# A change to a kernel

A Trainium2 kernel in raw Bass. Each change is traced through the code before it is run; then its result is given, and at the end why.

## The inputs

From the reference program:

~~~python
kernel_name = 'mk_metaformer_d1_conv_nchw512_r4_e4b340'
~~~

The reference program's inputs, by name, type and shape:

~~~text
x: float32 [16, 128, 32, 32]
L0_conv_Wq: float32 [8, 128, 16]
L0_conv_Wk: float32 [8, 128, 16]
L0_conv_Wv: float32 [8, 128, 16]
L0_conv_Wproj: float32 [128, 128]
L0_conv_bproj: float32 [128]
L0_ffn_w_gating: float32 [128, 16]
L0_ffn_w1: float32 [16, 128, 512]
L0_ffn_w2: float32 [16, 512, 128]
~~~

## The kernel

This version passes the check below. Parts that the changes do not touch are left out, as marked.

~~~python
from contextlib import ExitStack
import concourse.bass as bass
from concourse import mybir
FP32 = mybir.dt.float32
F32R = mybir.dt.float32r
BF16 = mybir.dt.bfloat16
I32 = mybir.dt.int32
ALU = mybir.AluOpType
ACT = mybir.ActivationFunctionType
AX = mybir.AxisListType
P = 128
B, C, T = 16, 128, 1024
# ... lines 13 to 15 left out
TB = T // P
HALF = T // 2
SCALE = 1.0 / float(D) ** 0.5
# ... lines 19 to 41 left out
E = 16
HID = 512
HC = HID // P
CAP = T * 2 * 2 // E
GATE_EPS = 1e-9
REG = B * T + P
ROWW = C + 4
SKIP = 1 << 20
BLOCKS = 2 * B * T // P + E
# ... lines 51 to 63 stand in the diff
def wait(eng, sem, value):
    if isinstance(value, int) and value <= 0:
        return
    eng.wait_ge(sem, value)
# ... lines 68 to 75 left out
def metaformer(nc, x, wq, wk, wv, wproj, bproj, wgate, w1, w2, out):
    ctx = ExitStack()
    with ctx:
        def sb(name, shape, dt=FP32):
            return ctx.enter_context(nc.sbuf_tensor("sb_" + name, shape, dt))
        def sem(name):
            return ctx.enter_context(nc.semaphore(name))
        x_v = x.rearrange("b c h w -> b c (h w)")
        out_v = out.rearrange("b c h w -> b c (h w)")
        sorted_rows = nc.dram_tensor("sorted_rows", (E * REG + P, ROWW), FP32, kind="Internal").ap()
        expert_out = nc.dram_tensor("expert_out", (2 * B * T, C), FP32, kind="Internal").ap()
        w2_dram = nc.dram_tensor("w2_dram", (E, HID, C), FP32, kind="Internal").ap()
        table_dram = nc.dram_tensor("table_dram", (2, 3 * P), I32, kind="Internal").ap()
# ... lines 89 to 95 stand in the diff
        qs, ks = stacks[:, 0], stacks[:, 1]
        w2_all = arena_b[:, :].bitcast(FP32).rearrange("p (e c d) -> p e c d", e=E, c=HC)
        arena_c = sb("arena_c", [P, 4 * T + 2 * T])
        parts = arena_c[:, 0:4 * T].rearrange("p (o l t) -> p o l t", o=2, l=2)
        parts_r = arena_c[:, 0:4 * T].bitcast(F32R).rearrange("p (o l t) -> p o l t", o=2, l=2)
        att = arena_c[:, 4 * T:5 * T]
        o_n = arena_c[:, 5 * T:6 * T].rearrange("p (s n d) -> p s n d", s=2, n=HALF // 32)
# ... lines 103 to 107 left out
        w1_blk = cut(WR * HID).rearrange("p (s h) -> p s h", s=WR)
        w2_blk = cut(WR * HID).rearrange("p (s h) -> p s h", s=WR)
        hid = cut(2 * HID).rearrange("p (s h) -> p s h", s=2)
        x1_all = sb("x1_all", [P, B, T])
        x_in = sb("x_in", [P, T])
        xt = sb("xt", [P, TB, P])
        res = sb("res", [P, T])
# ... lines 115 to 117 left out
        rows_i = rows[:, :, :, :].rearrange("p k j w -> p (k j w)").bitcast(I32).rearrange(
# ... lines 119 to 125 left out
        blk_y = arena_d[:, XR * ROWW:XR * ROWW + WR * P].rearrange("p (s d) -> p s d", s=WR)
        blk_xt = arena_d[:, XR * ROWW + WR * P:XR * ROWW + (WR + 2) * P].rearrange("p (s d) -> p s d", s=2)
        blk_dest = arena_d[:, XR * ROWW + (WR + 2) * P:XR * ROWW + (WR + 2) * P + WR].bitcast(I32)
# ... lines 129 to 148 left out
        before = counts[:, 0:TB * 3 * E].rearrange("p (j m e) -> p j m e", j=TB, m=3)
        totals = counts[:, TB * 3 * E:].rearrange("p (m e) -> p m e", m=3)
        small = sb("small", [P, 12, TB])
        kept_n = sb("kept_n", [P, E])
# ... lines 153 to 164 stand in the diff
        ident_b = sb("ident_b", [P, P], BF16)
        ones_b = sb("ones_b", [P, P], BF16)
        tri_b = sb("tri_b", [P, P], BF16)
        mean_m = tok[:, 0, :]
        neg_half = sb("neg_half", [P, TB])
        e_rev = sb("e_rev", [P, TB, E])
        reg_base = sb("reg_base", [P, E])
        part_no = sb("part_no", [P, 1])
        blk_no = sb("blk_no", [P, 3])
        ones_e = sb("ones_e", [P, E])
        iota_i = tok[:, 1:3, :].rearrange("p j c -> p (j c)").bitcast(I32)
# ... lines 176 to 182 left out
        banks = ctx.enter_context(nc.psum_tensor("banks", [P, 8, HALF], FP32))
        ps_score, ps_max = banks[:, 0:RING], banks[:, RING:2 * RING]
        ps_pv, misc = banks[:, 6], banks[:, 7]
        def misc_of(b):
            return banks[:, 4] if b == B - 1 else misc
# ... lines 188 to 204 stand in the diff
        setup_v = sem("setup_v")
        weights_in = sem("weights_in")
        wg_mean = sem("wg_mean")
        x_loaded = sem("x_loaded")
# ... lines 209 to 217 left out
        stacked = [[sem(f"stacked{g}_{l}") for l in range(LAYERS)] for g in range(G)]
# ... lines 219 to 250 left out
        route_b = sem("route_b")
        routed_parts = sem("routed_parts")
        dest_next = sem("dest_next")
        early_counted = sem("early_counted")
# ... lines 255 to 268 left out
        hid_psum = sem("hid_psum")
        hid_done = sem("hid_done")
        y_psum = sem("y_psum")
        dest_copied = sem("dest_copied")
# ... lines 273 to 279 stand in the diff
        out_stored = [sem(f"out_stored{s}") for s in range(2)]
        gp_passed = sem("gp_passed")
        sp_passed = sem("sp_passed")
        dve_passed = sem("dve_passed")
# ... lines 284 to 290 left out
        def _(sp):
# ... lines 292 to 326 left out
            sp.dma_start(bias[:, :], bproj.rearrange("(a c) -> a c", a=1).to_broadcast([P, C])).then_inc(weights_in, 16)
# ... lines 328 to 365 left out
            def load_w1(q):
                es = slice(QUARTER * q, QUARTER * (q + 1))
                sp.wait_ge(pv_done, 32 * (B - 1) + 29 + q)
                sp.dma_start(w1_all[:, es, :], w1_rows[:, es, :]).then_inc(w1_loaded, 16)
            sp.wait_ge(w2_copied_out, 16)
# ... lines 371 to 387 stand in the diff
            load_w1(3)
            sp.wait_ge(setup, SETUP)
            sp.dma_start(sorted_rows[E * REG:E * REG + P, :], pad_row[:, :]).then_inc(pads_written, 16)
            pad_regs = [sp.alloc_register(f"pad{e}") for e in range(E // 2)]
            def pad_half(half):
                sp.reg_load(pad_regs, pad_place[0:1, half * E // 2:(half + 1) * E // 2])
                for reg in pad_regs:
                    row = sp.snap(reg, min_val=0, max_val=E * REG)
                    sp.dma_start(sorted_rows[bass.ds(row, P), :], pad_row[:, :]).then_inc(pads_written, 16)
            sp.wait_ge(tab_in, 16)
            sp.wait_ge(scattered, 256 * EARLY)
            def load_block(r, s, table):
                i = XR * r + s
                row = sp.value_load(table[0:1, 1, i:i + 1] if isinstance(i, int) else table[0:1, 1, bass.ds(i, 1)],
                                    min_val=0, max_val=E * REG)
                wait_apart(sp, sp_passed, y_scaled, i - XR + 1)
# ... lines 404 to 428 stand in the diff
            with sp.Fori(LOAD_ROUND, EARLY_ROUND) as r:
                for s in range(XR):
                    load_block(r, s, tables[1])
            for r in range(EARLY_ROUND, ROUNDS):
# ... lines 433 to 460 stand in the diff
            def step(inst):
                nonlocal n
                n += 1
                inst.then_inc(setup, 1)
            def eye(view, pattern, cm, base_, op, fill):
                gp.wait_ge(setup, n)
                step(nc.gpsimd.affine_select(out=view, in_=view, compare_op=op, fill=fill, base=base_,
# ... lines 468 to 481 left out
            gp.wait_ge(setup, n)
            step(nc.gpsimd.memset(pad_row[:, C:C + 1].bitcast(I32), SKIP))
            at_i = 0
            gp.wait_ge(setup, n)
            for pattern, start, cm, num in (
                ([[0, TB], [-1, E]], E, 0, TB * E), ([[REG, E]], 0, 0, E),
                ([[P, TB], [B * T, 2]], 0, 1, TB * 2), ([[0, 1]], 0, 1, 1), ([[1, 3]], 0, 3, 3),
            ):
                step(nc.gpsimd.iota(iota_i[:, at_i:at_i + num], pattern=pattern, base=start, channel_multiplier=cm))
                at_i += num
            assert n == SETUP, n
            gp.wait_ge(setup, n)
            nc.gpsimd.memset(stacks_f[SIDE + 32:2 * SIDE, 0, :, :, :], 0.0).then_inc(key_rows, 1)
            nc.gpsimd.memset(stacks_f[SIDE + 32:2 * SIDE, 1, :, :, :], 1.0).then_inc(key_rows, 1)
            gp.wait_ge(key_rows, KEY_ROWS)
            def ln_factors(b, which, eps, stats_done, done):
                wait_apart(gp, gp_passed, stats_done, 16 * (b + 1))
                nc.gpsimd.tensor_scalar(ln_var[:, which, :], mean_var[:, which, :, 1], 1.0, eps,
                                        ALU.mult, ALU.add).then_inc(done, 1)
                nc.gpsimd.tensor_scalar(neg_mean[:, which, :], mean_var[:, which, :, 0], -1.0, 0.0,
                                        ALU.mult, ALU.add).then_inc(done, 1)
                wait_apart(gp, gp_passed, done, 3 * b + 2)
                nc.gpsimd.tensor_tensor(out=rstd[:, which, :], in0=ln_var[:, which, :], in1=neg_half[:, :],
                                        op=ALU.pow).then_inc(done, 1)
                wait_apart(gp, gp_passed, done, 3 * b + 3)
            def normalise_x(b):
                ln_factors(b, 0, LN1_EPS, ln1_stats, ln1_scale)
                for j in range(TB):
                    nc.gpsimd.tensor_scalar(xt[:, j, :], xt[:, j, :], neg_mean[:, 0, j:j + 1], rstd[:, 0, j:j + 1],
                                            ALU.add, ALU.mult).then_inc(xt_normed, 1)
            def split_qk(b, i):
                o, half = i // 2, i % 2
                cols = slice(half * HALF, (half + 1) * HALF)
                wait_apart(gp, gp_passed, qk_copied, 4 * b + i + 1)
                nc.gpsimd.tensor_scalar(parts_r[:, o, 0, cols], parts[:, o, 1, cols], 1.0, 0.0, ALU.mult,
                                        ALU.add).then_inc(qk_parts, 1)
                wait_apart(gp, gp_passed, qk_parts, 8 * b + 2 * i + 1)
                nc.gpsimd.tensor_tensor(out=parts_r[:, o, 1, cols], in0=parts[:, o, 1, cols],
                                        in1=parts[:, o, 0, cols], op=ALU.subtract).then_inc(qk_parts, 1)
            def place_v(b, g):
                wait_apart(gp, gp_passed, v_copied, 2 * (b + 1))
                wait_apart(gp, gp_passed, pv_done, 32 * b - 32 + 16 * (g + 1))
                nc.gpsimd.tensor_scalar(v_pad[:, :, HG * g:HG * g + HG, 0:D], v_st[:, :, HG * g:HG * g + HG, :],
                                        1.0, 0.0, ALU.mult, ALU.add).then_inc(v_placed, 1)
            def add_bias(b):
                wait_apart(gp, gp_passed, res_loaded, 16 * (b + 1))
                r3 = res[:, :].rearrange("p (j c) -> p j c", j=TB)
                nc.gpsimd.tensor_tensor(out=r3, in0=r3, in1=bias[:, :].unsqueeze(1).to_broadcast([P, TB, C]),
                                        op=ALU.add).then_inc(res_ready, 1)
            def normalise_tokens(b):
                ln_factors(b, 1, LN2_EPS, ln2_stats, ln2_scale)
                wait_apart(gp, gp_passed, scattered, 256 * b)
                for j in range(TB):
                    yield
                    nc.gpsimd.tensor_scalar(rows[:, 0, j, 0:C], tok[:, j, :], neg_mean[:, 1, j:j + 1],
                                            rstd[:, 1, j:j + 1], ALU.add, ALU.mult).then_inc(rows_normed, 1)
            def fold(out, tile, op, step, after):
                n, src = E // 2, tile
                while n:
                    dst = folds[:, :, 0:n] if n > 1 else out.unsqueeze(2)
# ... lines 542 to 547 left out
            def place_rows(b):
                count = [0]
                def step(inst):
                    inst.then_inc(route_b, 1)
                    count[0] += 1
                def after():
                    wait_apart(gp, gp_passed, route_b, ROUTE_B * b + count[0])
                def over(t):
                    return t.unsqueeze(1).to_broadcast([P, TB, E])
                m1, m2, m2s = (masks[:, :, i, :] for i in range(3))
                wait_apart(gp, gp_passed, cs_taken, b + 1)
                wait_apart(gp, gp_passed, route_a, ROUTE_A * (b + 1))
                step(nc.gpsimd.tensor_tensor(out=tmp[:, :, :], in0=before[:, :, 0, :], in1=m1, op=ALU.mult))
                yield
                after()
                yield from fold(small[:, 8, :], tmp, ALU.add, step, after)
                yield
                after()
                step(nc.gpsimd.tensor_scalar(kept_n[:, :], totals[:, 0, :], float(CAP), None, ALU.min))
                yield
                after()
                step(nc.gpsimd.tensor_tensor(out=tmp2[:, :, :], in0=before[:, :, 1, :], in1=over(kept_n[:, :]),
                                             op=ALU.add))
                yield
                after()
                step(nc.gpsimd.tensor_tensor(out=tmp2[:, :, :], in0=tmp2[:, :, :], in1=m2, op=ALU.mult))
                yield
                after()
                yield from fold(small[:, 9, :], tmp2, ALU.add, step, after)
                yield
                after()
                wait_apart(gp, gp_passed, scattered, 256 * b)
                for k in range(2):
                    step(nc.gpsimd.tensor_scalar(small[:, 8 + k, :], small[:, 8 + k, :], float(CAP), None, ALU.is_lt))
                    yield
                    after()
                    step(nc.gpsimd.tensor_tensor(out=small[:, 10 + k, :], in0=small[:, 3 + k, :], in1=small[:, 7, :],
                                                 op=ALU.mult))
                    yield
                    after()
                    nc.gpsimd.tensor_tensor(out=rows[:, k, :, C + 1], in0=small[:, 10 + k, :],
                                            in1=small[:, 8 + k, :], op=ALU.mult).then_inc(routed_parts, 1)
                    nc.gpsimd.tensor_copy(rows_i[:, k, :, C], dest_f[:, :, k]).then_inc(routed_parts, 1)
                step(nc.gpsimd.tensor_tensor(out=base2[:, :], in0=base[:, :], in1=totals[:, 0, :], op=ALU.add))
                yield
                after()
                for k, mask, start in ((0, m1, base), (1, m2s, base2)):
                    step(nc.gpsimd.tensor_tensor(out=tmp[:, :, :], in0=before[:, :, 2 * k, :], in1=over(start[:, :]),
                                                 op=ALU.add))
                    yield
                    after()
                    step(nc.gpsimd.tensor_tensor(out=tmp[:, :, :], in0=tmp[:, :, :], in1=mask, op=ALU.mult))
                    yield
                    after()
                    yield from fold(small[:, 8 + k, :], tmp, ALU.add, step, after)
                    yield
                    after()
                step(nc.gpsimd.tensor_tensor(out=base[:, :], in0=base2[:, :], in1=totals[:, 2, :], op=ALU.add))
                yield
                after()
                wait_apart(gp, gp_passed, routed_parts, 4 * (b + 1))
                nc.gpsimd.tensor_scalar(dest_f[:, :, :], dest_f[:, :, :], float(T), None,
                                        ALU.add).then_inc(dest_next, 1)
# ... lines 611 to 619 stand in the diff
                    wait(gp, routed, b + 1)
                    wait(gp, rows_copied, 2 * (b + 1))
                if unit is not None:
                    wait(gp, scores_ready, unit)
                nc.gpsimd.indirect_dma_start(
                    out=sorted_rows[:, :], out_offset=bass.IndirectOffsetOnAxis(ap=place[:, k, j:j + 1], axis=0),
                    in_=rows[:, k, j, :], in_offset=None).then_inc(scattered, 16)
            gp.wait_ge(weights_in, WEIGHTS)
            normalise_x(0)
            place_v(0, 0)
            def batch(b, first, last):
# ... lines 631 to 641 left out
                if not first:
                    for _ in normalise_tokens(b - 1):
# ... lines 644 to 646 left out
                        split_qk(b + 1, i)
                    place_v(b + 1, 0)
                add_bias(b)
                if not first:
# ... lines 651 to 657 stand in the diff
                batch(b, b == 0, b == B - 1)
            def scatter_y(r, s):
                wait_apart(gp, gp_passed, y_scaled, XR * r + s + 1)
                wait_apart(gp, gp_passed, dest_copied, XR * r + s + 1)
                nc.gpsimd.indirect_dma_start(
                    out=expert_out[:, :], out_offset=bass.IndirectOffsetOnAxis(ap=blk_dest[:, s % WR:s % WR + 1], axis=0),
                    in_=blk_y[:, s % WR, :], in_offset=None, bounds_check=2 * B * T - 1,
                    oob_is_err=False).then_inc(y_stored[s % WR], 16)
# ... lines 666 to 675 left out
            with gp.Fori(15, BLOCKS // XR) as r:
# ... lines 677 to 679 left out
        def _(act):
# ... lines 681 to 781 left out
            def scale_y(r, s):
                i = XR * r + s
                wait(act, y_stored[s % WR], 16 * (XR // WR * r + s // WR))
                wait(act, y_psum, i + 1)
                nc.scalar.activation(blk_y[:, s % WR, :], ps_o[s % WR], ACT.Copy,
# ... lines 787 to 802 left out
            with act.Fori(7, ROUNDS - 1) as r:
# ... lines 804 to 807 left out
            for s in range(XR):
                if s < XR - 1:
                    copy_block(ROUNDS - 1, s + 1)
                block_relu(ROUNDS - 1, s)
                scale_y(ROUNDS - 1, s - 1)
            scale_y(ROUNDS - 1, XR - 1)
        @block.vector
        def _(dve):
            def take_max(b, m):
# ... lines 817 to 820 left out
                nc.vector.tensor_reduce(out=m_red[:, s % 2, at:at + 1], in_=ps_max[:, m % SLOTS % RING, :], axis=AX.X,
                                        op=ALU.max).then_inc(max_taken, 1)
            def row_maxima(b, s):
# ... lines 824 to 826 left out
                nc.vector.tensor_reduce(out=m_neg[:, s % 2, :],
                                        in_=m_red[:, s % 2, :].rearrange("p (n s) -> p n s", s=2),
                                        axis=AX.X, op=ALU.max, negate=True).then_inc(m_ready, 1)
            def split_m(b, s, step):
# ... lines 831 to 837 left out
                if step == 1:
                    nc.vector.tensor_tensor(out=m_parts[:, :, :, 1, :], in0=neg, in1=m_parts_f[:, :, :, 0, :],
                                            op=ALU.subtract).then_inc(m_split, 1)
            def divide(b, s, step):
# ... lines 842 to 849 left out
                if step == 2:
                    nc.vector.tensor_tensor(out=o_n[:, half, :, D * g:D * (g + 1)], in0=o_t[:, :, 0:D],
                                            in1=o_rec[:, :].unsqueeze(2).to_broadcast([P, HALF // 32, D]),
                                            op=ALU.mult).then_inc(norm_steps, 1)
# ... lines 854 to 865 left out
            def add_residual(b, half):
                cols = slice(half * HALF, (half + 1) * HALF)
                wait(dve, pj_psum, 2 * b + half + 1)
                wait(dve, res_ready, b + 1)
                nc.vector.tensor_tensor(out=x1[:, cols], in0=misc_of(b)[:, :], in1=res[:, cols],
                                        op=ALU.add).then_inc(x1_ready, 1)
            def wide(t, n=E):
                return t.unsqueeze(2).to_broadcast([P, TB, n])
            def choose(b):
# ... lines 875 to 878 left out
                def after():
                    wait(dve, route_a, ROUTE_A * b + count[0])
# ... lines 881 to 883 left out
                nc.vector.tensor_tensor(out=gat[:, :, :], in0=misc_of(b)[:, 0:TB * E].rearrange("p (j e) -> p j e", j=TB),
                                        in1=wide(rstd[:, 1, :]), op=ALU.mult).then_inc(lg_taken, 1)
                wait(dve, lg_taken, b + 1)
                step(nc.vector.tensor_reduce(out=small[:, 0, :], in_=gat[:, :, :], axis=AX.X, op=ALU.max))
                after()
                nc.vector.tensor_tensor(out=gat[:, :, :], in0=gat[:, :, :], in1=wide(small[:, 0, :]),
                                        op=ALU.subtract).then_inc(gate_shifted, 1)
            def choose_experts(b):
# ... lines 892 to 895 left out
                def after():
                    wait(dve, route_a, ROUTE_A * b + count[0])
                m1, m2, m2s = (masks[:, :, i, :] for i in range(3))
                wait(dve, gate_exp, b + 1)
                step(nc.vector.tensor_reduce(out=small[:, 1, :], in_=tmp[:, :, :], axis=AX.X, op=ALU.add))
# ... lines 901 to 905 left out
                step(nc.vector.tensor_tensor(out=gat[:, :, :], in0=tmp[:, :, :], in1=wide(small[:, 2, :]), op=ALU.mult))
                yield
                after()
                for i, mask in ((0, m1), (1, m2)):
                    step(nc.vector.tensor_reduce(out=small[:, 3 + i, :], in_=gat[:, :, :], axis=AX.X, op=ALU.max))
# ... lines 911 to 916 left out
                    step(nc.vector.tensor_tensor(out=tmp[:, :, :], in0=tmp[:, :, :], in1=e_rev[:, :, :], op=ALU.mult))
                    yield
                    after()
                    step(nc.vector.tensor_reduce(out=small[:, 5, :], in_=tmp[:, :, :], axis=AX.X, op=ALU.max))
# ... lines 921 to 926 left out
                    if i == 0:
                        step(nc.vector.tensor_scalar(tmp[:, :, :], mask, -1.0, 1.0, ALU.mult, ALU.add))
                        yield
                        after()
                        step(nc.vector.tensor_tensor(out=gat[:, :, :], in0=gat[:, :, :], in1=tmp[:, :, :],
                                                     op=ALU.mult))
# ... lines 933 to 937 left out
                step(nc.vector.tensor_tensor(out=small[:, 6, :], in0=m1[:, :, 0], in1=m2[:, :, 0], op=ALU.mult))
                yield
                after()
                step(nc.vector.tensor_tensor(out=m2s[:, :, 0], in0=m2[:, :, 0], in1=small[:, 6, :], op=ALU.subtract))
                yield
                after()
                step(nc.vector.tensor_tensor(out=m2s[:, :, 1], in0=m2[:, :, 1], in1=small[:, 6, :], op=ALU.add))
# ... lines 945 to 948 left out
                step(nc.vector.tensor_tensor(out=small[:, 7, :], in0=small[:, 3, :], in1=small[:, 4, :], op=ALU.add))
                yield
                after()
                step(nc.vector.tensor_scalar(small[:, 7, :], small[:, 7, :], GATE_EPS, None, ALU.add))
                yield
                after()
                step(nc.vector.reciprocal(small[:, 7, :], small[:, 7, :]))
                yield
# ... lines 957 to 991 stand in the diff
                yield
                after()
                tab(nc.vector.tensor_single_scalar(blk_n[:, :], blk_n[:, :], 7, op=ALU.logical_shift_right))
                yield
                after()
                tab(nc.vector.memset(begins, 0.0))
                yield
                after()
# ... lines 1000 to 1009 stand in the diff
                yield
                after()
                tab(nc.vector.tensor_tensor_scan(out=ends, data0=ones_3, data1=number, initial=0.0,
# ... lines 1013 to 1035 stand in the diff
                yield
                after()
# ... lines 1038 to 1044 stand in the diff
                    tab(nc.vector.tensor_tensor(out=e_of, in0=e_of, in1=before_of, op=ALU.add))
                    yield
                    after()
                tab(nc.vector.tensor_scalar(before_of, e_of, float(REG), None, ALU.mult))
                yield
                after()
                tab(nc.vector.tensor_tensor(out=row_of, in0=row_of, in1=before_of, op=ALU.add))
                yield
                after()
                tab(nc.vector.tensor_scalar(row_of, row_of, 0.0, None, ALU.max))
# ... lines 1055 to 1057 left out
                tab(nc.vector.tensor_scalar(blk_i[:, 1, :], row_of, float(E * REG), None, ALU.min))
                tab(nc.vector.tensor_scalar(blk_i[:, 0, :], e_of, float(E - 1), None, ALU.min))
                assert tabs[0] == TAB_STEPS * (i + 1), tabs
# ... lines 1061 to 1067 left out
            for dst, num in ((e_rev[:, :, :].rearrange("p j e -> p (j e)"), TB * E), (reg_base[:, :], E),
                             (dest_f[:, :, :].rearrange("p j k -> p (j k)"), TB * 2), (part_no[:, :], 1),
                             (blk_no[:, :], 3)):
                nc.vector.tensor_copy(dst, iota_i[:, at_i:at_i + num]).then_inc(setup_v, 1)
                at_i += num
            nc.vector.tensor_copy(base[:, :], iota_i[:, TB * E:TB * E + E]).then_inc(setup_v, 1)
# ... lines 1074 to 1081 left out
            nc.vector.tensor_tensor(out=wg_c[:, :], in0=misc[:, 0:E], in1=wg_sb[:, :],
                                    op=ALU.subtract).then_inc(setup_v, 1)
            dve.wait_ge(setup_v, 11)
            nc.vector.tensor_scalar(wg_c[:, :], wg_c[:, :], -1.0, None, ALU.mult).then_inc(setup_v, 1)
            for i in range(4):
                o, half = i // 2, i % 2
                cols = slice(half * HALF, (half + 1) * HALF)
                dve.wait_ge(qk_copied, i + 1)
                nc.vector.tensor_copy(parts_r[:, o, 0, cols], parts[:, o, 1, cols]).then_inc(qk_parts, 1)
                dve.wait_ge(qk_parts, 2 * i + 1)
                nc.vector.tensor_tensor(out=parts_r[:, o, 1, cols], in0=parts[:, o, 1, cols], in1=parts[:, o, 0, cols],
                                        op=ALU.subtract).then_inc(qk_parts, 1)
# ... lines 1094 to 1099 left out
            def batch(b, first, last):
                for u in range(SLOTS):
# ... lines 1102 to 1115 left out
                    if not first:
# ... lines 1117 to 1124 left out
                        if u == 38:
                            choose(b - 1)
                        if u == 44:
                            choice = choose_experts(b - 1)
# ... lines 1129 to 1135 stand in the diff
                batch(b, False, False)
            batch(B - 1, False, True)
            for step in range(4):
                divide(B, -1, step)
# ... lines 1140 to 1149 left out
            def copy_weights(i, s, e):
                wait(dve, hid_psum, i - WR + 1)
                nc.vector.tensor_copy(w1_blk[:, s % WR, :], w1_all[:, bass.ds(e, 1), :].rearrange(
                    "p a h -> p (a h)")).then_inc(w1_copied, 1)
                wait(dve, y_psum, i - WR + 1)
                nc.vector.tensor_copy(w2_blk[:, s % WR, :], w2_all[:, bass.ds(e, 1), :, :].rearrange(
                    "p a c d -> p (a c d)")).then_inc(w2_copied, 1)
            def copy_dest(r, s):
                wait(dve, y_stored[s % WR], 16 * (XR // WR * r + s // WR))
# ... lines 1159 to 1172 stand in the diff
                nc.vector.tensor_tensor(out=o_of(b)[:, cols], in0=ps_y(b, half), in1=x1_all[:, b, cols],
                                        op=ALU.add).then_inc(out_ready, 1)
            def blocks(r, count, table, images=None, piece=None):
                experts = experts_of(XR * r + WLEAD, table)
                for s in range(XR):
                    if s < count:
                        copy_weights(XR * r + s + WLEAD, s + WLEAD, experts[s])
                    copy_dest(r, s)
                    if piece is not None:
                        piece(XR * r + s)
                    if images is not None:
                        if s == 0:
                            sum_y(images)
                        if s == 3:
                            add_x1(images, 0)
                            sum_y(images + 1)
                        if s == 4:
                            add_x1(images, 1)
                        if s == 6:
                            add_x1(images + 1, 0)
# ... lines 1193 to 1199 stand in the diff
                if i == 14:
                    norm_means(B - 1, 1, ln2_stats)
                if i == 20:
                    choose(B - 1)
                if 24 <= i < 48:
                    next(choice, None)
                if i == 89:
                    dve.wait_ge(routed, B)
                    nc.vector.tensor_scalar(pad_place[:, :], base[:, :], part_no[:, 0:1], None,
                                            ALU.add).then_inc(pads_ready, 1)
                if 91 <= i < 91 + TAB_STEPS:
                    next(listed, None)
            experts = experts_of(0, tables[0])
            for s in range(WLEAD):
                copy_weights(s, s, experts[s])
            for r in range(15):
                blocks(r, XR, tables[0], None, last_image)
            with dve.Fori(15, TABLE_ROUND) as r:
                blocks(r, XR, tables[0])
            dve.wait_ge(tab_in, 32)
            with dve.Fori(TABLE_ROUND, EARLY_ROUND) as r:
                blocks(r, XR, tables[1])
# ... lines 1222 to 1230 stand in the diff
                    add_x1(b, half)
        @block.tensor
        def _(pe):
            freed = [None]
# ... lines 1235 to 1404 left out
            def hidden(r, s):
# ... lines 1406 to 1409 left out
                for c in range(HC):
                    last = nc.tensor.matmul(ps_h[:, s % 2, c * P:(c + 1) * P], w1_blk[:, s % WR, c * P:(c + 1) * P],
                                            blk_xt[:, s % 2, :], start=True, stop=True)
                last.then_inc(hid_psum, 1)
            def outputs(i, s):
                wait(pe, hid_done, i + 1)
                wait(pe, w2_copied, i + 1)
                wait(pe, y_scaled, i - WR + 1)
                for c in range(HC):
                    last = nc.tensor.matmul(ps_o[s % WR], hid[:, s % 2, c * P:(c + 1) * P],
                                            w2_blk[:, s % WR, c * P:(c + 1) * P], start=(c == 0), stop=(c == HC - 1))
# ... lines 1421 to 1423 left out
                    transpose_block(r, s + 1)
                hidden(r, s)
                if not first:
                    outputs(XR * r + s - 1, s - 1)
# ... lines 1428 to 1435 stand in the diff
                        last = nc.tensor.transpose(ps_y(b, half)[:, j * P:(j + 1) * P],
                                                   y_of(b, 0)[:, TB // 2 * half + j, :], ident[:, :])
                    last.then_inc(yt_psum, 1)
            pe.wait_ge(m_copied, STAGES * B)
# ... lines 1440 to 1448 left out
            with pe.Fori(7, EARLY_ROUND) as r:
                for s in range(XR):
                    block_steps(r, s, False, False)
            for r in range(EARLY_ROUND, ROUNDS):
# ... lines 1453 to 1464 stand in the diff
_OUTS = [((16, 128, 32, 32), 'float32')]
def kernel(**inputs):
    import numpy as _np
    import concourse.bacc as _bacc
# ... lines 1469 to 1483 left out
~~~

## The check

Each version is built for the chip and then run in the instruction-level simulator with its race detector on. The run must end, and the outputs must be finite and agree with the reference within bounds. A version can fail by a data race, a semaphore race, a deadlock, NaN or inf, wrong values, a read of memory that it has not written, or a refusal by the build. The simulator fills memory that was never written with NaN and refuses most reads of bytes that still belong to an earlier tile.

## Change 1, to the kernel above

~~~diff
--- before.py
+++ after.py
@@ -51,13 +51,15 @@
 XR = 8
 WR = 4
 WLEAD = 3
-TAB_STEPS = 29
+TAB_STEPS = 32
 EARLY = 12
 EARLY_BLOCKS = EARLY * 2 * T // P + E
 EARLY_ROUND = EARLY_BLOCKS // XR + 1
+MIDDLE = 14
+MIDDLE_BLOCKS = MIDDLE * 2 * T // P + E
 ROUNDS = BLOCKS // XR
 FULL_BLOCKS = (EARLY * 2 * T - E * (P - 1)) // P
-LOAD_ROUND, TABLE_ROUND = 18, 19
+LOAD_ROUND, TABLE_ROUND = 19, 20
 assert XR * LOAD_ROUND <= FULL_BLOCKS and XR * TABLE_ROUND + WLEAD <= FULL_BLOCKS
 QUARTER = E // 4
 ROUTE_A, ROUTE_B = 23, 30
@@ -89,7 +91,7 @@
         arena_a = sb("arena_a", [P, PRING * HALF])
         probs = arena_a[:, :].rearrange("p (u t) -> p u t", u=PRING)
         w1_all = arena_a[:, :].rearrange("p (e h) -> p e h", e=E)
-        late_y = arena_a[:, :].rearrange("p (s k j d) -> p s k j d", s=B - EARLY, k=2, j=TB)
+        late_y = arena_a[:, 0:(B - MIDDLE) * 2 * T].rearrange("p (s k j d) -> p s k j d", s=B - MIDDLE, k=2, j=TB)
         arena_b = sb("arena_b", [P, 2 * G * LAYERS * T], F32R)
         stacks = arena_b[:, :].rearrange("p (o g l t) -> p o g l t", o=2, g=G, l=LAYERS)
         stacks_f = arena_b[:, :].bitcast(FP32).rearrange("p (o g l t) -> p o g l t", o=2, g=G, l=LAYERS)
@@ -153,12 +155,13 @@
         base2 = sb("base2", [P, E])
         base = sb("base", [P, E])
         early_base = sb("early_base", [P, E])
+        middle_base = sb("middle_base", [P, E])
         dest_f = sb("dest_f", [P, TB, 2])
         place = sb("place", [P, 2, TB], I32)
         pad_row = sb("pad_row", [P, ROWW])
         pad_place = sb("pad_place", [P, E], I32)
-        blk_f = sb("blk_f", [P, 13 * E + 18 * E + 9])
-        blk_n = sb("blk_n", [P, 3 * E], I32)
+        blk_f = sb("blk_f", [P, 17 * E + 12 * E + 9])
+        blk_n = sb("blk_n", [P, 4 * E], I32)
         blk_i = sb("blk_i", [P, 2, 3], I32)
         tables = [t.bitcast(I32).rearrange("o (n b) -> o n b", n=2) for t in (m_row[0:1, 0:4 * P], x_in[0:1, 0:6 * P])]
         ident = sb("ident", [P, P])
@@ -188,17 +191,17 @@
         ps_h, ps_xt = banks[:, 0:2], banks[:, 6:8]
         ps_o = [banks[:, 2 + s % 2, s // 2 * P:(s // 2 + 1) * P] for s in range(WR)]
         def y_of(b, k):
-            if b >= EARLY:
-                return late_y[:, b - EARLY, k]
+            if b >= MIDDLE:
+                return late_y[:, b - MIDDLE, k]
             if b % 2 == 0:
                 return (tok, xt)[k][:, :, :]
             return v_rows if k == 0 else flat_rows[:, 0:T].rearrange("p (j d) -> p j d", j=TB)
         def o_of(b):
-            if b >= EARLY:
+            if b >= MIDDLE:
                 return x1_all[:, b, :]
             return res[:, :] if b % 2 == 0 else flat_rows[:, T:2 * T]
         def ps_y(b, half):
-            return banks[:, 2 * (b % 2) + half, :] if b >= EARLY else banks[:, 4 + half, :]
+            return banks[:, 2 * (b % 2) + half, :] if b >= MIDDLE else banks[:, 4 + half, :]
         setup = sem("setup")
         key_rows = sem("key_rows")
         w2_copied_out = sem("w2_copied_out")
@@ -273,7 +276,7 @@
         y_scaled = sem("y_scaled")
         y_stored = [sem(f"y_stored{s}") for s in range(WR)]
         y_loaded = [sem(f"y_loaded{s}") for s in range(2)]
-        late_loaded = [sem(f"late_loaded{s}") for s in range(B - EARLY)]
+        late_loaded = [sem(f"late_loaded{s}") for s in range(B - MIDDLE)]
         y_summed = sem("y_summed")
         yt_psum = sem("yt_psum")
         out_ready = sem("out_ready")
@@ -371,17 +374,20 @@
             sp.wait_ge(scores_ready, SLOTS * (B - 1) + SLOTS // 2)
             load_w2(0)
             load_w2(2)
-            def load_table(i, cols):
+            def store_table(i):
                 sp.wait_ge(tab_steps, TAB_STEPS * (i + 1))
                 for n in range(2):
                     sp.dma_start(table_dram[n].rearrange("(p c) -> p c", p=P), blk_i[:, n, :]).then_inc(tab_out, 16)
+            def load_table(i, cols):
                 sp.wait_ge(tab_out, 32 * (i + 1))
                 sp.dma_start(tables[i][:, :, 0:cols], table_dram[:, 0:cols].rearrange("(o n) b -> o n b", o=1)).then_inc(
                     tab_in, 16)
             sp.wait_ge(m_loaded, 16 * SIDES * STAGES * B)
+            store_table(0)
+            load_w1(0)
             load_table(0, 2 * P)
-            for q in range(3):
-                load_w1(q)
+            load_w1(1)
+            load_w1(2)
             sp.wait_ge(scores_ready, SLOTS * B)
             load_w2(1)
             load_w2(3)
@@ -404,25 +410,34 @@
                 wait_apart(sp, sp_passed, dest_copied, i - XR + 1)
                 sp.dma_start(blk_in[:, s, :], sorted_rows[bass.ds(row, P), :]).then_inc(blk_loaded[s], 16)
             def load_y(b):
-                if b < EARLY:
+                if b < MIDDLE:
                     wait(sp, yt_psum, 2 * (b - 1))
                 for k in range(2):
                     sp.dma_start(y_of(b, k), expert_out[k * B * T + b * T:k * B * T + (b + 1) * T, :].rearrange(
                         "(j p) d -> p j d", p=P)).then_inc(
-                            y_loaded[b % 2] if b < EARLY else late_loaded[b - EARLY], 16)
+                            y_loaded[b % 2] if b < MIDDLE else late_loaded[b - MIDDLE], 16)
             def store_out(b):
                 wait(sp, out_ready, 2 * (b + 1))
                 sp.dma_start(out_v[b], o_of(b)).then_inc(out_stored[b % 2], 16)
             for s in range(XR):
                 load_block(0, s, tables[0])
             store_x1(B - 1)
-            with sp.Fori(1, LOAD_ROUND) as r:
+            with sp.Fori(1, 15) as r:
                 for s in range(XR):
                     load_block(r, s, tables[0])
             sp.wait_ge(pads_ready, 1)
-            for half in range(2):
-                pad_half(half)
+            pad_half(0)
+            for s in range(XR):
+                load_block(15, s, tables[0])
+            pad_half(1)
+            for s in range(XR):
+                load_block(16, s, tables[0])
+            store_table(1)
+            for s in range(XR):
+                load_block(17, s, tables[0])
             load_table(1, 3 * P)
+            for s in range(XR):
+                load_block(18, s, tables[0])
             sp.wait_ge(tab_in, 32)
             sp.wait_ge(scattered, 256 * B)
             sp.wait_ge(pads_written, 16 * (E + 1))
@@ -433,28 +448,30 @@
                 b = 2 * (r - EARLY_ROUND)
                 for s in range(XR):
                     load_block(r, s, tables[1])
-                    if s == 4 and b < EARLY:
+                    if s == 4 and b < MIDDLE:
                         for t in range(WR):
-                            sp.wait_ge(y_stored[t], 16 * EARLY_BLOCKS // WR)
+                            sp.wait_ge(y_stored[t], 16 * (EARLY_BLOCKS if b < EARLY else MIDDLE_BLOCKS) // WR)
                         load_y(b)
-                    if s == 5 and 0 < b <= EARLY:
+                    if s == 5 and 0 < b < MIDDLE:
                         store_out(b - 2)
-                    if s == 7 and b < EARLY:
+                    if s == 7 and b < MIDDLE:
                         load_y(b + 1)
                     if s == 1 and b >= 4:
                         store_out(b - 3)
-            store_out(EARLY - 1)
+            store_out(MIDDLE - 3)
             for s in range(WR):
                 sp.wait_ge(y_stored[s], 16 * (BLOCKS // WR))
-            for b in range(EARLY, B):
+            for b in range(MIDDLE, B):
                 load_y(b)
-            for b in range(EARLY, B):
+            store_out(MIDDLE - 2)
+            store_out(MIDDLE - 1)
+            for b in range(MIDDLE, B):
                 for half in range(2):
                     cols = slice(half * HALF, (half + 1) * HALF)
                     sp.wait_ge(out_ready, 2 * b + half + 1)
                     sp.dma_start(out_v[b, :, cols], o_of(b)[:, cols]).then_inc(out_stored[b % 2], 16)
             for s in range(2):
-                sp.wait_ge(out_stored[s], 16 * (B // 2) + 16 * (B - EARLY) // 2)
+                sp.wait_ge(out_stored[s], 16 * (B // 2) + 16 * (B - MIDDLE) // 2)
         @block.gpsimd
         def _(gp):
             n = 0
@@ -611,9 +628,9 @@
                 nc.gpsimd.tensor_copy(place[:, :, :], small[:, 8:10, :]).then_inc(routed, 1)
                 wait_apart(gp, gp_passed, dest_next, b + 1)
                 assert count[0] == ROUTE_B, count
-            def keep_counts():
-                wait(gp, route_b, ROUTE_B * EARLY)
-                nc.gpsimd.tensor_copy(early_base[:, :], base[:, :]).then_inc(early_counted, 1)
+            def keep_counts(images, kept):
+                wait(gp, route_b, ROUTE_B * images)
+                nc.gpsimd.tensor_copy(kept[:, :], base[:, :]).then_inc(early_counted, 1)
             def scatter(b, n, unit=None):
                 k, j = n // TB, n % TB
                 if n == 0:
@@ -651,7 +668,9 @@
                     for _ in place_rows(b - 1):
                         pass
                     if b == EARLY:
-                        keep_counts()
+                        keep_counts(EARLY, early_base)
+                    if b == MIDDLE:
+                        keep_counts(MIDDLE, middle_base)
                     for n in range(16 if last else 8):
                         scatter(b - 1, n, at + 96 + (2 if last else 4) * n)
             for b in range(B):
@@ -957,35 +976,35 @@
                 after()
                 assert count[0] == ROUTE_A, count
             tabs = [0]
-            def list_blocks(i, all_base):
+            def list_blocks(i, mid_base, all_base):
                 def tab(inst):
                     tabs[0] += 1
                     inst.then_inc(tab_steps, 1)
                 def after():
                     dve.wait_ge(tab_steps, tabs[0])
-                counted = blk_f[:, 0:3 * E].rearrange("p (n e) -> p n e", n=3)
-                kinds = blk_f[:, 0:3 * E]
-                begins = blk_f[:, 3 * E:7 * E]
-                number, ends = blk_f[:, 7 * E:10 * E], blk_f[:, 10 * E:13 * E]
-                le = blk_f[:, 13 * E:22 * E].rearrange("p (c e) -> p c e", c=3)
-                lb = blk_f[:, 22 * E:31 * E].rearrange("p (c e) -> p c e", c=3)
-                e_of, before_of, row_of = (blk_f[:, 31 * E + 3 * k:31 * E + 3 * k + 3] for k in range(3))
-                ones_3 = blk_f[:, 13 * E:16 * E]
+                counted = blk_f[:, 0:4 * E].rearrange("p (n e) -> p n e", n=4)
+                kinds = blk_f[:, 0:4 * E]
+                begins = blk_f[:, 4 * E:9 * E]
+                number, ends = blk_f[:, 9 * E:13 * E], blk_f[:, 13 * E:17 * E]
+                le = blk_f[:, 17 * E:29 * E].rearrange("p (c e) -> p c e", c=3)
+                e_of, before_of, row_of = (blk_f[:, 29 * E + 3 * k:29 * E + 3 * k + 3] for k in range(3))
+                ones_3 = blk_f[:, 17 * E:21 * E]
                 def three(t):
-                    return t.unsqueeze(1).to_broadcast([P, 3, 3 * E])
-                dve.wait_ge(early_counted, 1)
+                    return t.unsqueeze(1).to_broadcast([P, 3, 4 * E])
+                dve.wait_ge(early_counted, 2)
                 tab(nc.vector.tensor_tensor(out=counted[:, 0, :], in0=early_base[:, :], in1=reg_base[:, :],
                                             op=ALU.subtract))
                 yield
                 after()
-                tab(nc.vector.tensor_tensor(out=counted[:, 2, :], in0=all_base[:, :], in1=reg_base[:, :],
-                                            op=ALU.subtract))
-                yield
-                after()
+                for k, kept in ((2, mid_base), (3, all_base)):
+                    tab(nc.vector.tensor_tensor(out=counted[:, k, :], in0=kept[:, :], in1=reg_base[:, :],
+                                                op=ALU.subtract))
+                    yield
+                    after()
                 tab(nc.vector.tensor_scalar(counted[:, 1, :], counted[:, 0, :], float(P - 1), None, ALU.add))
                 yield
                 after()
-                tab(nc.vector.tensor_scalar(counted[:, 2, :], counted[:, 2, :], float(P - 1), None, ALU.add))
+                tab(nc.vector.tensor_scalar(counted[:, 2:4, :], counted[:, 2:4, :], float(P - 1), None, ALU.add))
                 yield
                 after()
                 tab(nc.vector.tensor_scalar(blk_n[:, :], kinds, 0.0, None, ALU.add))
@@ -1000,10 +1019,10 @@
                 tab(nc.vector.tensor_copy(kinds, blk_n[:, :]))
                 yield
                 after()
-                tab(nc.vector.tensor_copy(begins[:, E:3 * E], kinds[:, 0:2 * E]))
-                yield
-                after()
-                tab(nc.vector.tensor_tensor(out=number, in0=kinds, in1=begins[:, 0:3 * E], op=ALU.subtract))
+                tab(nc.vector.tensor_copy(begins[:, E:4 * E], kinds[:, 0:3 * E]))
+                yield
+                after()
+                tab(nc.vector.tensor_tensor(out=number, in0=kinds, in1=begins[:, 0:4 * E], op=ALU.subtract))
                 yield
                 after()
                 tab(nc.vector.memset(ones_3, 1.0))
@@ -1013,23 +1032,23 @@
                                                  op0=ALU.mult, op1=ALU.add))
                 yield
                 after()
-                tab(nc.vector.tensor_tensor(out=number, in0=number, in1=begins[:, 0:3 * E], op=ALU.add))
-                yield
-                after()
-                tab(nc.vector.tensor_tensor(out=number, in0=number, in1=begins[:, 1:3 * E + 1], op=ALU.subtract))
+                tab(nc.vector.tensor_tensor(out=number, in0=number, in1=begins[:, 0:4 * E], op=ALU.add))
+                yield
+                after()
+                tab(nc.vector.tensor_tensor(out=number, in0=number, in1=begins[:, 1:4 * E + 1], op=ALU.subtract))
                 yield
                 after()
                 tab(nc.vector.tensor_tensor(out=le, in0=three(ends),
-                                            in1=blk_no[:, :].unsqueeze(2).to_broadcast([P, 3, 3 * E]), op=ALU.is_le))
+                                            in1=blk_no[:, :].unsqueeze(2).to_broadcast([P, 3, 4 * E]), op=ALU.is_le))
                 yield
                 after()
                 tab(nc.vector.tensor_reduce(out=e_of, in_=le, axis=AX.X, op=ALU.add))
                 yield
                 after()
-                tab(nc.vector.tensor_tensor(out=lb, in0=le, in1=three(number), op=ALU.mult))
-                yield
-                after()
-                tab(nc.vector.tensor_reduce(out=before_of, in_=lb, axis=AX.X, op=ALU.add))
+                tab(nc.vector.tensor_tensor(out=le, in0=le, in1=three(number), op=ALU.mult))
+                yield
+                after()
+                tab(nc.vector.tensor_reduce(out=before_of, in_=le, axis=AX.X, op=ALU.add))
                 yield
                 after()
                 tab(nc.vector.tensor_tensor(out=row_of, in0=blk_no[:, :], in1=before_of, op=ALU.subtract))
@@ -1038,7 +1057,7 @@
                 tab(nc.vector.tensor_scalar(row_of, row_of, float(P), None, ALU.mult))
                 yield
                 after()
-                for _ in range(2):
+                for _ in range(3):
                     tab(nc.vector.tensor_scalar(before_of, e_of, float(E), -float(E), ALU.is_ge, ALU.mult))
                     yield
                     after()
@@ -1129,7 +1148,7 @@
                         if u >= 44 and u % UNITS not in BUSY:
                             next(choice, None)
                     if last and u == 88:
-                        for _ in list_blocks(0, early_base):
+                        for _ in list_blocks(0, early_base, early_base):
                             pass
             batch(0, True, False)
             for b in range(1, B - 1):
@@ -1159,14 +1178,14 @@
                 wait(dve, blk_loaded[s], 16 * (r + 1))
                 nc.vector.tensor_copy(blk_dest[:, s % WR:s % WR + 1], blk_in[:, s, C:C + 1].bitcast(I32)).then_inc(dest_copied, 1)
             def sum_y(b):
-                if b < EARLY:
+                if b < MIDDLE:
                     wait(dve, y_loaded[b % 2], 32 * (b // 2 + 1))
                 else:
-                    dve.wait_ge(late_loaded[b - EARLY], 32)
+                    dve.wait_ge(late_loaded[b - MIDDLE], 32)
                 nc.vector.tensor_tensor(out=y_of(b, 0), in0=y_of(b, 0), in1=y_of(b, 1),
                                         op=ALU.add).then_inc(y_summed, 1)
             def add_x1(b, half):
-                if b < EARLY:
+                if b < MIDDLE:
                     wait(dve, out_stored[b % 2], 16 * (b // 2))
                 wait(dve, yt_psum, 2 * b + half + 1)
                 cols = slice(half * HALF, (half + 1) * HALF)
@@ -1193,7 +1212,7 @@
                         if s == 7:
                             add_x1(images + 1, 1)
             choice = choose_experts(B - 1)
-            listed = list_blocks(1, base)
+            listed = list_blocks(1, middle_base, base)
             def last_image(i):
                 if 6 <= i < 14:
                     norm_stats(B - 1, 1, tok_copied, ln2_stats, i - 6)
@@ -1222,9 +1241,9 @@
             dve.wait_ge(x1_stored, 16 * B)
             for r in range(EARLY_ROUND, ROUNDS):
                 b = 2 * (r - EARLY_ROUND)
-                blocks(r, XR if r < ROUNDS - 1 else XR - WLEAD, tables[1], b if b < EARLY else None)
-            sum_y(EARLY)
-            for b in range(EARLY, B):
+                blocks(r, XR if r < ROUNDS - 1 else XR - WLEAD, tables[1], b if b < MIDDLE else None)
+            sum_y(MIDDLE)
+            for b in range(MIDDLE, B):
                 if b + 1 < B:
                     sum_y(b + 1)
                 for half in range(2):
@@ -1428,8 +1447,8 @@
             def transpose_y(b):
                 wait(pe, y_summed, b + 1)
                 for half in range(2):
-                    if b >= EARLY:
-                        wait(pe, out_ready, 2 * b - 4 + half + 1 if b > EARLY + 1 else 2 * EARLY)
+                    if b >= MIDDLE:
+                        wait(pe, out_ready, 2 * b - 4 + half + 1 if b > MIDDLE + 1 else 2 * MIDDLE)
                     else:
                         wait(pe, out_ready, 2 * b - 2 + half + 1)
                     for j in range(TB // 2):
@@ -1453,12 +1472,12 @@
                 b = 2 * (r - EARLY_ROUND)
                 for s in range(XR):
                     block_steps(r, s, False, r == ROUNDS - 1 and s == XR - 1)
-                    if s in (3, 6) and b < EARLY:
+                    if s in (3, 6) and b < MIDDLE:
                         transpose_y(b + s // 4)
             outputs(BLOCKS - 1, XR - 1)
             pe.wait_ge(hid_done, BLOCKS)
             pe.wait_ge(y_scaled, BLOCKS)
-            for b in range(EARLY, B):
+            for b in range(MIDDLE, B):
                 transpose_y(b)
 _INS = ['x', 'L0_conv_Wq', 'L0_conv_Wk', 'L0_conv_Wv', 'L0_conv_Wproj', 'L0_conv_bproj', 'L0_ffn_w_gating',
         'L0_ffn_w1', 'L0_ffn_w2']
~~~

### Trace

**Step 1. Hunks in order.**
1. Constants: `TAB_STEPS` 29→32, new `MIDDLE`=14 and `MIDDLE_BLOCKS`, `LOAD_ROUND`=19, `TABLE_ROUND`=20.
2. `late_y`: view of arena_a cut to two images.
3. New `middle_base`; `blk_f` and `blk_n` resized.
4. `y_of`, `o_of`, `ps_y`: threshold now MIDDLE.
5. `late_loaded`: two semaphores.
6. SP: `load_table` split into `store_table` and `load_table`; `load_w1(0)` moved between them.
7. SP: loads of rounds 15 to 18 unrolled among `pad_half`, `store_table(1)`, `load_table(1)`; final loads and stores use MIDDLE.
8. Pool: `keep_counts(images, kept)`, called twice.
9. Vector: `list_blocks` has four kinds, in-place `le`, and three expert-skip passes.
10. Its callers pass a third argument; `sum_y`, `add_x1` and the tail move to MIDDLE.
11. PE: `transpose_y` and its loop move to MIDDLE.

**Step 2. Constants.** BLOCKS = 256+16 = 272 and ROUNDS = 34. EARLY_BLOCKS = 208 and EARLY_ROUND = 27. MIDDLE_BLOCKS = 224+16 = 240. FULL_BLOCKS = (24576−2032)//128 = 176. The assert needs 8·19 = 152 ≤ 176 and 8·20+3 = 163 ≤ 176. Both hold.

**Step 3. Shapes.** `late_y` takes 2·2·T = 4096 elements, and s·k·j·d = 2·2·8·128 = 4096. `blk_f` is 29E+9: kinds 0:4E, begins 4E:9E, number 9E:13E, ends 13E:17E, le 17E:29E (3·4E), then 9 scalars. `begins[:, 1:4 * E + 1]` lies inside 5E. `ones_3` is 17E:21E, used by the scan before `le` overwrites it. Bytes per partition change by −128 (blk_f), +64 (blk_n) and +64 (middle_base), a net of zero before any padding.

**Step 4. Is the new `early_counted` wait met?** `dve.wait_ge(early_counted, 2)` is reached first in Vector's batch 15 at u == 88. Pool issues the increments in batch 12 (`keep_counts(EARLY, early_base)`) and batch 14 (`keep_counts(MIDDLE, middle_base)`). Each copy waits for `route_b` ≥ 30·images. Two increments come from one in-order engine and the wait is for the full count, so it is met. The first list is given `early_base` for both later kinds, so kinds 2 and 3 are defined.

**Step 5. Steps of `list_blocks`, counted for TAB_STEPS.** early subtract 1; two-trip loop 3; add P−1 4; add to 2:4 5; to blk_n 6; shift 7; memset begins 8; copy kinds 9; copy begins 10; number 11; ones 12; scan 13; number add 14; number subtract 15; le 16; e_of 17; le·number 18; before_of 19; row_of 20; times P 21; three trips of two, 27; times REG 28; add 29; max 30; blk_i[1] 31; blk_i[0] 32. The total is 32, so the assert `tabs[0] == TAB_STEPS * (i + 1)` would hold for a generator run to its end. In the first use, `for _ in list_blocks(0, early_base, early_base)` runs to its end, so `tab_steps` reaches 32.

**Step 6. SP's first table.** `store_table(0)` waits for 32. `load_w1(0)` waits `pv_done` ≥ 480+29 = 509, then `load_table(0)` waits `tab_out` ≥ 32, both DMAs in full. Does the attention tail need table 0? The printed Vector code uses it only in `experts_of(0, tables[0])`, after the batches. Nothing printed makes this order circular.

**Step 7. Is the second list run to its end?** It is driven only by `last_image`:
`if 91 <= i < 91 + TAB_STEPS: next(listed, None)`.
The bound is now 123. The calls come from `piece(XR * r + s)`, and the piece is passed only in `for r in range(15): blocks(r, XR, tables[0], None, last_image)`. The largest i is 8·14+7 = 119. So i = 91..119 gives 29 calls, where the old bound of 120 fitted exactly.

How many calls does the body need? Each of the printed steps 1 to 29 is followed by a `yield`. One `next` therefore runs at most one step there: call 1 runs step 1 and call 29 runs step 29 (row_of plus before_of). Steps 30, 31 and 32 stay unissued. Lines 1055 to 1057 lie after step 30, so they cannot alter this.

Could a later line drain the generator? The following lines are `with dve.Fori(15, TABLE_ROUND)`, which passes no piece, then `dve.wait_ge(tab_in, 32)`, then the Fori to EARLY_ROUND, and the tail in the diff. None names `listed`. The assert at the end of the generator is never reached, so the build has nothing to object to there.

**Step 8. Consequence.** `tab_steps` stops at 32+29 = 61. SP runs rounds 1 to 14, `pads_ready` (fired at i = 89, which is reached), pad half 0, round 15, pad half 1, round 16, then `store_table(1)` with `sp.wait_ge(tab_steps, 64)`. No other printed line increments `tab_steps`. SP stops there and never loads round 17. In the Fori over 15..19, Vector's `copy_dest` waits `blk_loaded[s]` ≥ 16·(17+1) and stops at round 17. Vector's later `tab_in` ≥ 32 would also never be met. Even without round 17, SP never issues table 1.

**Step 9. Can SP reach that point without an earlier fault?** Rounds 15 and 16 read rows of blocks up to 135, below the 176 full early blocks. Pads start at `base`, the end of all counted rows, so the rows are disjoint. The earlier `tab_in` wait protecting table 0 is unchanged.

**Step 10. Remaining places.** `out_stored` per parity: 7 whole stores plus 2 halves give 144 = 128+16·2//2. In the rounds, b = 0..12 gives sums for images 0 to 13. At b = 12, `y_stored` waits 16·60. `store_out(11)`, `store_out(12)` and `store_out(13)` follow in the tail. `transpose_y(14)` and `transpose_y(15)` wait `out_ready` ≥ 28, and Vector supplies 28. All of this lies beyond the stop.

**Step 11. Weighing.** The missing three steps are fixed by Python counts, independent of any schedule: 61 against a wait for 64. No earlier fault was found. The forecast is a hang, with SP at `store_table(1)` and Vector behind it on round 17.

Verdict before the run: it deadlocks (chance of passing: 3 in 100).

### Result

The version deadlocked.

~~~text
DeadlockException: Deadlock detected!
simulate(): machine quiescent with 5 timeline(s) still parked — deadlock:
  The program has branches, so an instruction said to be still to come may never run.
  Core 0: SP is stuck at I-3387 (DMACopy, kernel.py:380): tab_steps (Sem160) is 61 and must be >= 64. Everything found on this core that adds to it has run; DVE I-23963 (TensorTensor, kernel.py:1070) is the last in program order.
  Core 0: PE is stuck at I-39211 (EventSemaphore, just before kernel.py:1423): blk_loaded0 (Sem165) is 272 and must be >= 288. SP I-3404 (DMACopy, kernel.py:411) would add 16, but comes 7 instructions after I-3387, where SP is stuck; 9 more instructions would add to it.
  Core 0: ACT is stuck at I-14638 (EventSemaphore, just before kernel.py:795): blk_tr (Sem173) is 136 and must be >= 137. PE I-39067 (Matmult, kernel.py:1423) adds 1 on each pass of its loop, and PE is stuck in that loop at I-39211; 62 more instructions would add to it.
  Core 0: PL is stuck at I-8582 (EventSemaphore, just before kernel.py:681): y_scaled (Sem181) is 134 and must be >= 135. ACT I-14562 (Activation, kernel.py:805) adds 1 on each pass of its loop, and ACT is stuck in that loop at I-14638; 16 more instructions would add to it.
  Core 0: DVE is stuck at I-24134 (RegisterAlu, just before kernel.py:1174): y_psum (Sem179) is 134 and must be >= 135. PE I-39087 (Matmult, kernel.py:1438) adds 1 on each pass of its loop, and PE is stuck in that loop at I-39211; 64 more instructions would add to it.
~~~

## Trying a fix

Steps 7 and 8 found this fault: `last_image` makes 29 calls, so `tab_steps` (Sem160) stays at 61, and SP's I-3387 in `store_table(1)` needs 64. A repair must issue the last three steps; draining `listed` after round 14 does so without moving the read of `base`.

~~~diff
--- before.py
+++ after.py
@@ -1234,4 +1234,6 @@
             for r in range(15):
                 blocks(r, XR, tables[0], None, last_image)
+            for _ in listed:
+                pass
             with dve.Fori(15, TABLE_ROUND) as r:
                 blocks(r, XR, tables[0])
~~~

The drain issues steps 30 to 32 right after i = 119, each ordered by `after()`, and brings `tab_steps` to 64. It depends only on Vector's earlier work and on loads that SP issues before `store_table(1)`, so no circular wait is seen. The assert on `TAB_STEPS` is now reached and should hold at 64. The remaining risk is a second fault in the four-kind table or the tail, which the hang kept hidden; the recount of both found none. Chance of passing: 88 in 100.

The patched version passed the check.

The run confirms the fault and the drain, which cures it by issuing the missing table steps. The patched version was not run on a chip. "each ordered by `after()`" is false: no `after()` is printed between steps 31 and 32, which write different parts of `blk_i`. "depends only on" is false too: rounds 0 to 14 also wait for PE and ACT. Only the last steps' interleaving with blocks is given up; an earlier window in `last_image` is another place to mend, provided that the step that reads `base` still comes after `dve.wait_ge(routed, B)` at i = 89.

## Why change 1 failed

The rule comes from the code: a wait needs its increments in the program, and a generator issues only what its `next` calls reach. Before the change, `TAB_STEPS` = 29 put the window at i = 91..119, which ended exactly at the last index of `for r in range(15)`. A chip would hang too (not run): the Trainium skill's page "Debugging Trainium Hangs" names unsatisfiable semaphore waits as a cause.

The trace in hindsight. The forecast was right, by the true cause; steps 7 and 8 decided it. Step 8 errs on where Vector stops: "`copy_dest` waits `blk_loaded[s]` ≥ 16·(17+1) and stops at round 17". The message has it waiting for `y_psum` ≥ 135, which is `copy_weights` with i − 3 = 135, so i = 138 = 8·16+7+3: round 16, s = 7. Step 11 repeats it with "Vector behind it on round 17"; PE is the engine that waits for the load of the round 17 block. Step 6 is also too narrow in saying that Vector uses table 0 only in `experts_of(0, tables[0])`: the printed `blocks(r, XR, tables[0], ...)` calls use it too, but they also come after the batches, so the step's conclusion stands. The result confirms that SP gets through rounds 15 and 16. Step 10's later counts lie beyond the stop, and the patched version's pass supports them.

To carry over. When a change adds steps to a generator that is advanced once per loop index, compare the calls the loop can really make with the steps required, because a bound written with the new constant may lie past the last index. An assert at the generator's end does not fire if that end is never reached.
